# A change to a kernel

A Trainium2 kernel in Tile for eight cores. Each change is traced through the code before it is run; then its result is given, and at the end why.

## The inputs

From the reference program:

~~~python
kernel_name = 'mk_seq_postln_d1_jaxref_r8_7f47a7'
~~~

The reference program's inputs, by name, type and shape, before any split over the cores:

~~~text
L0_attn_x_BSE: bfloat16 [4, 1024, 128]
L0_attn_w_q: bfloat16 [128, 16, 64]
L0_attn_w_k: bfloat16 [128, 16, 64]
L0_attn_w_v: bfloat16 [128, 16, 64]
L0_attn_w_o: bfloat16 [128, 16, 64]
L0_ffn_W_exp: bfloat16 [128, 512]
L0_ffn_b_exp: bfloat16 [512]
L0_ffn_up_weights: bfloat16 [9, 256, 2, 2]
L0_ffn_up_bias: bfloat16 [512]
L0_ffn_down_weights: bfloat16 [9, 256, 2, 2]
L0_ffn_W_con: bfloat16 [512, 128]
L0_ffn_b_con: bfloat16 [128]
L0_ffn_down_bias: bfloat16 [128]
~~~

## The kernel

This version passes the check below. Lines that stand in the diff are not repeated here, as marked.

~~~python
# ... lines 1 to 23 stand in the diff
        sps = es.enter_context(tc.tile_pool(name="sps", bufs=2, space=PSUM))
        ops = es.enter_context(tc.tile_pool(name="ops", bufs=2, space=PSUM))
        mps = es.enter_context(tc.tile_pool(name="mps", bufs=2, space=PSUM))
# ... lines 27 to 361 stand in the diff
~~~

## The check

Each version is built for the chip and then run in the instruction-level simulator with its race detector on. The run must end, and the outputs must be finite and agree with the reference within bounds. A version can fail by a data race, a semaphore race, a deadlock, NaN or inf, wrong values, a read of memory that it has not written, or a refusal by the build. The simulator fills memory that was never written with NaN and refuses most reads of bytes that still belong to an earlier tile. Tile gives a tile its slot at its first write; tiles of one tag take their slots in the order in which the code first writes them, while other ready work may be reordered; a deadlock over slots is found when the kernel is built.

## Change 1, to the kernel above

~~~diff
--- before.py
+++ after.py
@@ -1,23 +1,23 @@
+from contextlib import ExitStack
 import concourse.bass as bass
 from concourse import mybir
 from concourse.masks import make_identity
 BF = mybir.dt.bfloat16
 F32 = mybir.dt.float32
+I32 = mybir.dt.int32
 ALU = mybir.AluOpType
 ACT = mybir.ActivationFunctionType
+AX = mybir.AxisListType
 PSUM = bass.MemoryType.PSUM
 EPS = 1e-5
+RG = [list(range(8))]
 def input_shard_spec():
     return {"L0_attn_x_BSE": (("core_a", "core_b"), None, None)}
 def kernel(tc, ins, outs):
     nc = tc.nc
     out = outs[0]
     x = ins["L0_attn_x_BSE"]
-    pid = nc.partition_id()
-    par = pid % 2
-    from contextlib import ExitStack
-    es = ExitStack()
-    with es:
+    with ExitStack() as es:
         cst = es.enter_context(tc.tile_pool(name="cst", bufs=1))
         wrk = es.enter_context(tc.tile_pool(name="wrk", bufs=3))
         ptp = es.enter_context(tc.tile_pool(name="ptp", bufs=4))
@@ -27,335 +27,373 @@
         def misc(name="misc", dt=F32):
             return mps.tile([128, 512] if dt == F32 else [128, 1024], dt, name=name, tag="misc")
         xk = cst.tile([128, 8, 128], BF, name="xk")
-        nc.sync.dma_start(out=xk[0:1, 0, :], in_=x[0, 0:1, :])
-        nc.sync.dma_start(out=xk[1:128, 0, :], in_=x[0, bass.ds(par, 127), :])
-        nc.sync.dma_start(out=xk[:, 1:8, :], in_=x[0, bass.ds(par + 127, 896), :].rearrange("(j p) d -> p j d", p=128))
-        wq = cst.tile([128, 1024], BF, name="wq")
-        wk = cst.tile([128, 1024], BF, name="wk")
-        wv = cst.tile([128, 1024], BF, name="wv")
-        wo = cst.tile([128, 1024], BF, name="wo")
-        nc.scalar.dma_start(out=wq[:], in_=ins["L0_attn_w_q"][:, :, :].rearrange("e h k -> e (h k)"))
-        nc.scalar.dma_start(out=wk[:], in_=ins["L0_attn_w_k"][:, :, :].rearrange("e h k -> e (h k)"))
-        nc.sync.dma_start(out=wv[:], in_=ins["L0_attn_w_v"][:, :, :].rearrange("e h k -> e (h k)"))
-        nc.sync.dma_start(out=wo[:], in_=ins["L0_attn_w_o"][:, :, :].rearrange("e h k -> e (h k)"))
-        wexp = cst.tile([128, 512], BF, name="wexp")
-        nc.sync.dma_start(out=wexp[:], in_=ins["L0_ffn_W_exp"][:, :])
-        wcon = cst.tile([128, 4, 128], BF, name="wcon")
-        nc.sync.dma_start(out=wcon[:], in_=ins["L0_ffn_W_con"][:, :].rearrange("(c p) d -> p c d", p=128))
-        bexp = cst.tile([128, 4], BF, name="bexp")
-        upb = cst.tile([128, 4], BF, name="upb")
-        with nc.allow_non_contiguous_dma(reason="small bias columns"):
-            nc.sync.dma_start(out=bexp[:], in_=ins["L0_ffn_b_exp"][:].rearrange("(c p) -> p c", p=128))
-            nc.sync.dma_start(out=upb[:], in_=ins["L0_ffn_up_bias"][:].rearrange("(c p) -> p c", p=128))
-        brow = cst.tile([128, 128], BF, name="brow")
-        nc.gpsimd.memset(brow[:], 0.0)
-        nc.sync.dma_start(out=brow[0:1, :], in_=ins["L0_ffn_b_con"][:].rearrange("(o d) -> o d", o=1))
-        nc.sync.dma_start(out=brow[1:2, :], in_=ins["L0_ffn_down_bias"][:].rearrange("(o d) -> o d", o=1))
-        wst = []
+        nc.sync.dma_start(out=xk[:, 0:2, :], in_=x[0, 0:256, :].rearrange("(j p) d -> p j d", p=128))
+        nc.sync.dma_start(out=xk[:, 2:8, :], in_=x[0, 256:1024, :].rearrange("(j p) d -> p j d", p=128))
+        pid = nc.partition_id()
+        par = pid % 2
+        chunk = pid // 2
+        other = chunk * 2 + (1 - par)
+        wq = cst.tile([128, 512], BF, name="wq")
+        wk = cst.tile([128, 512], BF, name="wk")
+        wv = cst.tile([128, 512], BF, name="wv")
+        wo = cst.tile([128, 512], BF, name="wo")
+        def load_heads(eng, dst, key):
+            eng.dma_start(out=dst[:].rearrange("e (h k) -> e h k", k=64), in_=ins[key][:, bass.ds(par * 8, 8), :])
+        load_heads(nc.scalar, wk, "L0_attn_w_k")
+        load_heads(nc.sync, wq, "L0_attn_w_q")
+        load_heads(nc.scalar, wv, "L0_attn_w_v")
+        load_heads(nc.sync, wo, "L0_attn_w_o")
+        ident = cst.tile([128, 128], BF, name="ident")
+        make_identity(nc, ident[:])
+        nc.scalar.preload_act_table(ACT.Exp)
+        va = cst.tile([128, 8, 8, 65], BF, name="va")
+        nc.gpsimd.memset(va[:, :, :, 64:65], 1.0)
         bw = [ins["L0_ffn_up_weights"], ins["L0_ffn_down_weights"]]
+        wst = [cst.tile([128, 2, 2 ** s * 4], BF, name=f"wst{s}") for s in range(7)]
         for s in range(7):
             r = 2 ** s
-            w = cst.tile([128, 2, 4, r * 4], BF, name=f"wst{s}")
+            n = 64 // r
             for side in range(2):
-                src = bw[side][s, :, :, :].rearrange("(c n w) a b -> n c (w a b)", c=4, w=r)
-                n = 64 // r
-                for c in range(4):
-                    srcc = src[:, c, :].unsqueeze(1).to_broadcast([n, 2 * r, 4 * r])
-                    nc.gpsimd.dma_start(out=w[:, side, c, :], in_=srcc)
-            wst.append(w)
+                src = bw[side][s, bass.ds(chunk * 64, 64), :, :].rearrange("(n w) a b -> n (w a b)", w=r)
+                nc.sync.dma_start(out=wst[s][:, side, :], in_=src.unsqueeze(1).to_broadcast([n, 2 * r, 4 * r]))
         w7 = cst.tile([128, 2, 2, 4], BF, name="w7")
         w8 = cst.tile([128, 2, 2, 4], BF, name="w8")
         for side in range(2):
-            nc.gpsimd.dma_start(out=w7[:, side, :, :], in_=bw[side][7, :, :, :].rearrange("(n p) a b -> p n (a b)", p=128))
-            nc.gpsimd.dma_start(out=w8[:, side, :, :], in_=bw[side][8, :, :, :].rearrange("(n p) a b -> p n (a b)", p=128))
-        ident = cst.tile([128, 128], BF, name="ident")
-        make_identity(nc, ident[:])
-        nhalf = cst.tile([128, 1], F32, name="nhalf")
+            nc.sync.dma_start(out=w7[:, side, :, :], in_=bw[side][7, :, :, :].rearrange("(n p) a b -> p n (a b)", p=128))
+            nc.sync.dma_start(out=w8[:, side, :, :], in_=bw[side][8, :, :, :].rearrange("(n p) a b -> p n (a b)", p=128))
+        wexp = cst.tile([128, 128], BF, name="wexp")
+        nc.sync.dma_start(out=wexp[:], in_=ins["L0_ffn_W_exp"][:, bass.ds(chunk * 128, 128)])
+        wcon = cst.tile([128, 4, 128], BF, name="wcon")
+        nc.sync.dma_start(out=wcon[:], in_=ins["L0_ffn_W_con"][:, :].rearrange("(c p) d -> p c d", p=128))
+        bexp = cst.tile([128, 1], BF, name="bexp")
+        upb = cst.tile([128, 4], BF, name="upb")
+        brow = cst.tile([2, 128], BF, name="brow")
+        with nc.allow_non_contiguous_dma(reason="small bias columns"):
+            nc.sync.dma_start(out=bexp[:], in_=ins["L0_ffn_b_exp"][bass.ds(chunk * 128, 128)].rearrange("(p o) -> p o", o=1))
+            nc.sync.dma_start(out=upb[:], in_=ins["L0_ffn_up_bias"][:].rearrange("(c p) -> p c", p=128))
+        nc.sync.dma_start(out=brow[0:1, :], in_=ins["L0_ffn_b_con"][:].rearrange("(o d) -> o d", o=1))
+        nc.sync.dma_start(out=brow[1:2, :], in_=ins["L0_ffn_down_bias"][:].rearrange("(o d) -> o d", o=1))
+        hident = cst.tile([128, 128], BF, name="hident")
+        nc.gpsimd.tensor_scalar(out=hident[:], in0=ident[:], scalar1=0.5, scalar2=None, op0=ALU.mult)
+        nhalf = cst.tile([128, 4], F32, name="nhalf")
         nc.gpsimd.memset(nhalf[:], -0.5)
-        ones2 = cst.tile([128, 128], BF, name="ones2")
-        nc.gpsimd.memset(ones2[:], 0.0)
-        nc.gpsimd.memset(ones2[0:2, :], 1.0)
-        zo = cst.tile([1, 2], F32, name="zo")
-        nc.gpsimd.memset(zo[:, 0:1], 0.0)
-        nc.gpsimd.memset(zo[:, 1:2], 1.0)
-        pz = cst.tile([1, 1], F32, name="pz")
-        nc.sync.dma_start(out=pz[:], in_=zo[0:1, bass.ds(par, 1)])
-        NPD = 3
-        pdiag = []
-        for i in range(NPD):
-            p = cst.tile([128, 4, 256], BF, name=f"pdiag{i}")
-            nc.vector.memset(p[:], 0.0)
-            pdiag.append(p)
-        va = cst.tile([128, 8, 16, 65], BF, name="va")
-        nc.gpsimd.memset(va[:, :, :, 64:65], 1.0)
-        nc.scalar.preload_act_table(ACT.Exp)
-        xkT = cst.tile([128, 1024], BF, name="xkT")
-        ps = misc("xtp", BF)
-        for j in range(8):
-            nc.tensor.transpose(ps[:, j * 128:(j + 1) * 128], xk[:, j, :], ident[:])
-        nc.vector.tensor_copy(xkT[:], ps[:])
-        xqT = cst.tile([128, 512], BF, name="xqT")
-        nc.vector.tensor_copy(xqT[:], xkT[:].rearrange("p (n two) -> p n two", two=2)[:, :, 1])
-        def wtrans(src, name, eng):
-            dst = cst.tile([128, 8, 128], BF, name=name)
-            ps = misc(name + "p", BF)
-            for j in range(8):
-                nc.tensor.transpose(ps[:, j * 128:(j + 1) * 128], src[:, j * 128:(j + 1) * 128], ident[:])
-            if eng == "a":
-                nc.scalar.copy(dst[:].rearrange("p a b -> p (a b)"), ps[:])
-            else:
-                nc.vector.tensor_copy(dst[:].rearrange("p a b -> p (a b)"), ps[:])
-            return dst
-        wqT = wtrans(wq, "wqT", "a")
-        wkT = wtrans(wk, "wkT", "v")
-        msb = cst.tile([128, 16, 128], BF, name="msb")
-        for g in range(4):
-            for hh in range(2):
-                ps = misc("mp")
-                for q in range(2):
-                    c = g * 2 + q
-                    nc.tensor.matmul(ps[:, q * 128:(q + 1) * 128], lhsT=wqT[hh * 64:hh * 64 + 64, c, :], rhs=wkT[hh * 64:hh * 64 + 64, c, :], start=True, stop=True)
-                dst = msb[:].rearrange("p (c two) e -> p c two e", two=2)[:, g * 2:g * 2 + 2, hh, :]
-                src = ps[:, 0:256].rearrange("p (c e) -> p c e", c=2)
-                if hh:
-                    nc.vector.tensor_copy(dst, src)
-                else:
-                    nc.scalar.copy(dst, src)
-        at = cst.tile([128, 4, 16, 128], BF, name="at")
-        def a_proj(h):
-            ps = misc("ap")
-            nc.tensor.matmul(ps[:], lhsT=msb[:, h, :], rhs=xqT[:], start=True, stop=True)
-            nc.vector.tensor_copy(at[:, :, h, :], ps[:].rearrange("p (t q) -> p t q", t=4))
-        def v_proj(j, hg, eng):
-            ps = misc("vp")
-            nc.tensor.matmul(ps[:, 0:256], lhsT=xkT[:, j * 128:(j + 1) * 128], rhs=wv[:, hg * 256:(hg + 1) * 256], start=True, stop=True)
-            dst = va[:, j, hg * 4:hg * 4 + 4, 0:64]
-            src = ps[:, 0:256].rearrange("p (h k) -> p h k", h=4)
+        ones2 = cst.tile([2, 128], BF, name="ones2")
+        nc.gpsimd.memset(ones2[:], 1.0)
+        xT = cst.tile([128, 1024], BF, name="xT")
+        qT = cst.tile([128, 4, 1024], BF, name="qT")
+        kT = cst.tile([128, 4, 1024], BF, name="kT")
+        def evac(eng, dst, src):
             if eng == "a":
                 nc.scalar.copy(dst, src)
             else:
                 nc.vector.tensor_copy(dst, src)
-        onb = {}
-        rall = cst.tile([128, 4, 16], F32, name="rall")
-        x1b = cst.tile([128, 4, 128], BF, name="x1b")
-        x1T = cst.tile([128, 512], BF, name="x1T")
-        woT_box = {}
-        def layer_norm(ps, dst, name):
-            st = wrk.tile([128, 6], F32, name=name + "st", tag="st")
-            mv = wrk.tile([128, 2], F32, name=name + "mv", tag="mv")
-            rs = wrk.tile([128, 1], F32, name=name + "rs", tag="rs")
-            nc.vector.bn_stats(out=st[:], in_=ps)
-            nc.vector.bn_aggr(out=mv[:], in_=st[:])
-            ve = wrk.tile([128, 1], F32, name=name + "ve", tag="ve")
-            nc.vector.tensor_scalar_add(ve[:], mv[:, 1:2], EPS)
-            nc.gpsimd.tensor_tensor(rs[:], ve[:], nhalf[:], op=ALU.pow)
-            nc.vector.tensor_scalar(out=dst, in0=ps, scalar1=mv[:, 0:1], scalar2=rs[:], op0=ALU.subtract, op1=ALU.mult)
+        def proj_x(t, eng):
+            ps = misc("xtp", BF)
+            for b in range(2):
+                nc.tensor.transpose(ps[:, b * 128:(b + 1) * 128], xk[:, 2 * t + b, :], ident[:])
+            evac(eng, xT[:, 256 * t:256 * t + 256], ps[:, 0:256])
+        def proj_qk(t, w, dst, hp0, n, eng):
+            ps = misc("qkp")
+            for i in range(n):
+                hp = hp0 + i
+                nc.tensor.matmul(ps[:, i * 256:(i + 1) * 256], lhsT=w[:, hp * 128:(hp + 1) * 128], rhs=xT[:, 256 * t:256 * t + 256], start=True, stop=True)
+            evac(eng, dst[:, hp0:hp0 + n, 256 * t:256 * t + 256], ps[:, 0:n * 256].rearrange("p (n q) -> p n q", n=n))
+        def proj_v(j, eng):
+            ps = misc("vp")
+            nc.tensor.matmul(ps[:], lhsT=xT[:, j * 128:(j + 1) * 128], rhs=wv[:], start=True, stop=True)
+            evac(eng, va[:, j, :, 0:64], ps[:].rearrange("p (h k) -> p h k", h=8))
+        woT = cst.tile([128, 4, 128], BF, name="woT")
+        def proj_wo():
+            ps = misc("wop", BF)
+            for c in range(4):
+                nc.tensor.transpose(ps[:, c * 128:(c + 1) * 128], wo[:, c * 128:(c + 1) * 128], ident[:])
+            nc.vector.tensor_copy(woT[:].rearrange("p a b -> p (a b)"), ps[:, 0:512])
+        def projections(t):
+            e = "v"
+            return [
+                lambda: proj_x(t, e),
+                lambda: proj_qk(t, wq, qT, 0, 2, e),
+                lambda: proj_qk(t, wk, kT, 0, 2, e),
+                lambda: proj_v(2 * t, e),
+                lambda: proj_v(2 * t + 1, e),
+                lambda: proj_qk(t, wq, qT, 2, 2, e),
+                lambda: proj_qk(t, wk, kT, 2, 2, e),
+            ]
         class Unit:
             pass
         units = []
-        for t in (3, 2, 1, 0):
-            for hg in range(4):
-                u = Unit()
-                u.t, u.hg, u.diag, u.first, u.last = t, hg, True, True, t == 0
-                units.append(u)
-                for jp in range(t):
+        for t in range(4):
+            for hp in range(4):
+                for jp in list(range(t)) + [None]:
                     u = Unit()
-                    u.t, u.hg, u.diag, u.jp, u.first, u.last = t, hg, False, jp, False, jp == t - 1
+                    u.t, u.hp, u.jp = t, hp, jp
+                    u.diag = jp is None
+                    u.first = (jp == 0) if t else True
+                    u.last = u.diag
                     units.append(u)
-        ndiag = [0]
         def s_mm(u):
-            t, hg = u.t, u.hg
+            t, hp = u.t, u.hp
             ps = sps.tile([128, 2, 512], F32, name="s", tag="s")
-            mv = at[:, t, hg * 4:hg * 4 + 4, :]
+            p = ptp.tile([128, 2, 512], BF, name="pt", tag="pt")
+            def mm(dst, hh, j, q0, n):
+                r0 = hh * 64
+                nc.tensor.matmul(dst, lhsT=kT[r0:r0 + 64, hp, j * 128:(j + 1) * 128], rhs=qT[r0:r0 + 64, hp, q0:q0 + n], start=True, stop=True, skip_group_check=True)
             if u.diag:
-                j0, j1 = 2 * t, 2 * t + 1
-                for b in range(2):
-                    pv = ps[:, b, 0:384].rearrange("p (h c) -> p h c", h=2)
-                    nc.tensor.matmul(pv[:, :, 64:192], lhsT=xkT[:, j0 * 128:(j0 + 1) * 128], rhs=mv[:, 2 * b:2 * b + 2, :], start=True, stop=True, skip_group_check=True)
-                for b in range(2):
-                    pv = ps[:, b, 0:384].rearrange("p (h c) -> p h c", h=2)
-                    nc.tensor.matmul(pv[:, :, 0:64], lhsT=xkT[:, j1 * 128:(j1 + 1) * 128], rhs=mv[:, 2 * b:2 * b + 2, 64:128], start=True, stop=True, skip_group_check=True)
-                p = pdiag[ndiag[0] % NPD]
-                ndiag[0] += 1
-                nc.scalar.activation(p[:].rearrange("p (b h) c -> p b h c", b=2)[:, :, :, 64:256], ps[:, :, 0:384].rearrange("p b (h c) -> p b h c", h=2), ACT.Exp, scale=0.125)
-                nc.gpsimd.affine_select(out=p[:, :, 64:192], in_=p[:, :, 64:192], pattern=[[0, 4], [0, 2], [2, 64]], compare_op=ALU.is_ge, fill=0.0, base=1, channel_multiplier=-1)
-                u.p = p
+                for hh in range(2):
+                    mm(ps[:, hh, 0:256], hh, 2 * t, 256 * t, 256)
+                for hh in range(2):
+                    mm(ps[:, hh, 256:384], hh, 2 * t + 1, 256 * t + 128, 128)
+                nc.scalar.activation(p[:, :, 0:384], ps[:, :, 0:384], ACT.Exp, scale=0.125)
+                pm = p[:].rearrange("p h (b q) -> p h b q", q=128)[:, :, 0::2, :]
+                nc.gpsimd.affine_select(out=pm, in_=pm, pattern=[[0, 2], [0, 2], [1, 128]], compare_op=ALU.is_ge, fill=0.0, base=0, channel_multiplier=-1)
             else:
                 for b in range(2):
-                    j = 2 * u.jp + b
-                    nc.tensor.matmul(ps[:, b, :], lhsT=xkT[:, j * 128:(j + 1) * 128], rhs=mv.rearrange("p h q -> p (h q)"), start=True, stop=True)
-                p = ptp.tile([128, 2, 4, 128], BF, name="pt", tag="pt")
-                nc.scalar.activation(p[:].rearrange("p b h q -> p b (h q)"), ps[:], ACT.Exp, scale=0.125)
-                u.p = p
+                    for hh in range(2):
+                        mm(ps[:, hh, b * 256:(b + 1) * 256], hh, 2 * u.jp + b, 256 * t, 256)
+                nc.scalar.activation(p[:], ps[:], ACT.Exp, scale=0.125)
+            u.p = p
+        rall = [cst.tile([128, 4, 2, 2], F32, name=f"rall{t}") for t in range(4)]
+        ot = [cst.tile([128, 4, 256], BF, name=f"ot{t}") for t in range(2)]
         obox = {}
         def av_mm(u):
-            t, hg = u.t, u.hg
+            t, hp = u.t, u.hp
             if u.first:
-                obox[(t, hg)] = ops.tile([128, 4, 65], F32, name="o", tag="o")
-            o = obox[(t, hg)]
-            for hh in range(4):
-                h = hg * 4 + hh
-                for b in range(2):
-                    if u.diag:
-                        j = 2 * t + b
-                        st = u.p[:, hh, 128:256] if b == 0 else u.p[:, hh, 0:128]
+                obox[(t, hp)] = ops.tile([128, 2, 2, 65], F32, name="o", tag="o")
+            o = obox[(t, hp)]
+            blocks = []
+            for hh in range(2):
+                if u.diag:
+                    blocks += [(0, hh, 2 * t, 0), (1, hh, 2 * t, 128), (1, hh, 2 * t + 1, 256)]
+                else:
+                    blocks += [(qt, hh, 2 * u.jp + b, b * 256 + qt * 128) for b in range(2) for qt in range(2)]
+            for i, (qt, hh, j, c0) in enumerate(blocks):
+                nc.tensor.matmul(o[:, qt, hh, :], lhsT=u.p[:, hh, c0:c0 + 128], rhs=va[:, j, 2 * hp + hh, :], start=(u.first and i == 0), stop=u.last, skip_group_check=True)
+            if u.last:
+                r = rall[t][:, hp, :, :]
+                nc.vector.reciprocal(r, o[:, :, :, 64])
+                on = wrk.tile([128, 2, 2, 64], BF, name="on", tag="on")
+                nc.vector.tensor_tensor(out=on[:], in0=o[:, :, :, 0:64], in1=r.unsqueeze(3).to_broadcast([128, 2, 2, 64]), op=ALU.mult)
+                u.on = on
+        def o_transpose(u):
+            ps = misc("otp", BF)
+            for qt in range(2):
+                nc.tensor.transpose(ps[:, qt * 128:(qt + 1) * 128], u.on[:, qt, :, :].rearrange("p h k -> p (h k)"), ident[:])
+            nc.vector.tensor_copy(ot[u.t % 2][:, u.hp, :], ps[:, 0:256])
+        ysend = [cst.tile([128, 130], BF, name=f"ysend{t}") for t in range(4)]
+        yrecv = [cst.tile([128, 8, 130], BF, name=f"yrecv{t}") for t in range(4)]
+        yown = [cst.tile([128, 128], F32, name=f"yown{t}") for t in range(4)]
+        pre = [cst.tile([128, 128], F32, name=f"pre{t}") for t in range(4)]
+        x1T = [cst.tile([128, 128], BF, name=f"x1T{t}") for t in range(4)]
+        of = [cst.tile([128, 128], BF, name=f"of{t}") for t in range(4)]
+        wsend = cst.tile([128, 260], BF, name="wsend")
+        wall = cst.tile([128, 8, 260], BF, name="wall")
+        every = [cst.tile([128, 8, 128], BF, name=f"every{t}") for t in range(4)]
+        def layer_norm(src, dst):
+            st = wrk.tile([128, 6], F32, name="st", tag="st")
+            mv = wrk.tile([128, 2], F32, name="mv", tag="mv")
+            rs = wrk.tile([128, 1], F32, name="rs", tag="rs")
+            ve = wrk.tile([128, 1], F32, name="ve", tag="ve")
+            nc.vector.bn_stats(out=st[:], in_=src)
+            nc.vector.bn_aggr(out=mv[:], in_=st[:])
+            nc.vector.tensor_scalar_add(ve[:], mv[:, 1:2], EPS)
+            nc.gpsimd.tensor_tensor(rs[:], ve[:], nhalf[:, 0:1], op=ALU.pow)
+            nc.vector.tensor_scalar(out=dst, in0=src, scalar1=mv[:, 0:1], scalar2=rs[:], op0=ALU.subtract, op1=ALU.mult)
+        with tc.collective(replica_groups=RG, shared_outs=[wall[:]] + [b[:] for b in yrecv] + [e[:] for e in every], sems=9) as cc:
+            def bcast(dst, src, k):
+                inc = cc.remote_dma_broadcast_einops(dst[:], src[:], remote_sem=cc.sems[k], repeat="R p f -> S p R f")
+                cc.wait_inc(cc.sems[k], inc, acquire=[dst[:]])
+            def finish_t(t):
+                y = misc("y")
+                for qt in range(2):
+                    yq = y[:, qt * 128:(qt + 1) * 128]
+                    nc.tensor.matmul(yq, lhsT=xT[:, 256 * t + 128 * qt:256 * t + 128 * qt + 128], rhs=hident[:], start=True, stop=False)
+                    for hp in range(4):
+                        nc.tensor.matmul(yq, lhsT=ot[t % 2][:, hp, qt * 128:(qt + 1) * 128], rhs=woT[:, hp, :], start=False, stop=(hp == 3))
+                nc.vector.tensor_copy(ysend[t][:, 0:128], y[:, bass.ds((1 - par) * 128, 128)])
+                rf = rall[t][:].rearrange("p a b c -> p (a b c)")
+                g1 = wrk.tile([128, 16], F32, name="g1", tag="g1")
+                g2 = wrk.tile([128, 16], F32, name="g2", tag="g2")
+                nc.vector.tensor_scalar(out=g1[:], in0=rf, scalar1=1e-30, scalar2=None, op0=ALU.is_ge)
+                nc.vector.scalar_tensor_tensor(out=g2[:], in0=rf, scalar=1e30, in1=g1[:], op0=ALU.is_le, op1=ALU.mult)
+                nc.vector.memset(ysend[t][:, 129:130], 0.0)
+                nc.vector.tensor_reduce(out=ysend[t][:, 128:129], in_=g2[:], axis=AX.X, op=ALU.min)
+                bcast(yrecv[t], ysend[t], t)
+                nc.vector.tensor_copy(yown[t][:], y[:, bass.ds(par * 128, 128)])
+            def recv_t(t):
+                nc.vector.tensor_tensor(out=pre[t][:], in0=yown[t][:], in1=yrecv[t][:, bass.ds(other, 1), 0:128].rearrange("p o d -> p (o d)"), op=ALU.add)
+            def norm1(t):
+                x1b = wrk.tile([128, 128], BF, name="x1b", tag="x1b")
+                layer_norm(pre[t][:], x1b[:])
+                ps = misc("x1p", BF)
+                nc.tensor.transpose(ps[:, 0:128], x1b[:], ident[:])
+                nc.vector.tensor_copy(x1T[t][:], ps[:, 0:128])
+            kk = cst.tile([128, 2, 2, 2, 2, 2], F32, name="kk")
+            prep = {}
+            def ffn_prep_pool():
+                eng = nc.gpsimd
+                m1 = cst.tile([128, 7], F32, name="m1")
+                m0 = cst.tile([128, 7], F32, name="m0")
+                idx = cst.tile([128, 1], I32, name="idx")
+                nc.gpsimd.iota(idx[:], pattern=[[0, 1]], base=0, channel_multiplier=1)
+                ib = cst.tile([128, 7], I32, name="ib")
+                for s in range(7):
+                    nc.vector.tensor_scalar(out=ib[:, s:s + 1], in0=idx[:], scalar1=s, scalar2=1, op0=ALU.logical_shift_right, op1=ALU.bitwise_and)
+                nc.vector.tensor_copy(m1[:], ib[:])
+                nc.vector.tensor_scalar(out=m0[:], in0=m1[:], scalar1=-1.0, scalar2=1.0, op0=ALU.mult, op1=ALU.add)
+                yield
+                tcur = None
+                for s in range(7):
+                    r = 2 ** s
+                    w4 = wst[s][:].rearrange("p a (w o i) -> p a o w i", o=2, i=2)
+                    sel = cst.tile([128, 2, 2, r], F32, name=f"sel{s}")
+                    sel1 = cst.tile([128, 2, 2, r], F32, name=f"selb{s}")
+                    eng.tensor_scalar(out=sel[:], in0=w4[:, :, :, :, 0], scalar1=m0[:, s:s + 1], scalar2=None, op0=ALU.mult)
+                    eng.tensor_scalar(out=sel1[:], in0=w4[:, :, :, :, 1], scalar1=m1[:, s:s + 1], scalar2=None, op0=ALU.mult)
+                    yield
+                    eng.tensor_tensor(sel[:], sel[:], sel1[:], op=ALU.add)
+                    if tcur is None:
+                        tcur = sel[:].rearrange("p a o w -> p a (o w)")
                     else:
-                        j = 2 * u.jp + b
-                        st = u.p[:, b, hh, :]
-                    nc.tensor.matmul(o[:, hh, :], lhsT=st, rhs=va[:, j, h, :], start=(u.first and hh == 0 and b == 0), stop=(u.last and b == 1), skip_group_check=True)
-            if u.last:
-                finish_o(t, hg, o)
-        ot = cst.tile([128, 2, 8, 128], BF, name="ot")
-        def finish_o(t, hg, o):
-            if hg == 0:
-                onb[t] = wrk.tile([128, 1024], BF, name="on", tag="on")
-            on = onb[t]
-            r = rall[:, t, hg * 4:hg * 4 + 4]
-            nc.vector.reciprocal(r, o[:, :, 64])
-            nc.vector.tensor_tensor(out=on[:, hg * 256:(hg + 1) * 256].rearrange("p (h k) -> p h k", h=4), in0=o[:, :, 0:64], in1=r.unsqueeze(2).to_broadcast([128, 4, 64]), op=ALU.mult)
-        def finish_t1(t):
-            on = onb[t]
-            ps = misc("otp", BF)
-            for c in range(8):
-                nc.tensor.transpose(ps[:, c * 128:(c + 1) * 128], on[:, c * 128:(c + 1) * 128], ident[:])
-            nc.vector.tensor_copy(ot[:, t % 2, :, :].rearrange("p c q -> p (c q)"), ps[:])
-            y = misc("y")
-            nc.tensor.matmul(y[:, 0:128], lhsT=xqT[:, t * 128:(t + 1) * 128], rhs=ident[:], start=True, stop=False)
-            for c in range(8):
-                nc.tensor.matmul(y[:, 0:128], lhsT=ot[:, t % 2, c, :], rhs=woT_box["w"][:, c, :], start=False, stop=(c == 7))
-            layer_norm(y[:, 0:128], x1b[:, t, :], "l1")
-            ps = misc("x1p", BF)
-            nc.tensor.transpose(ps[:, 0:128], x1b[:, t, :], ident[:])
-            nc.vector.tensor_copy(x1T[:, t * 128:(t + 1) * 128], ps[:, 0:128])
-        kk = cst.tile([128, 2, 2, 2, 2, 2], F32, name="kk")
-        prep = {}
-        def ffn_prep_pool():
-            eng = nc.gpsimd
-            m1 = cst.tile([128, 7], F32, name="m1")
-            m0 = cst.tile([128, 7], F32, name="m0")
-            idx = cst.tile([128, 1], mybir.dt.int32, name="idx")
-            nc.gpsimd.iota(idx[:], pattern=[[0, 1]], base=0, channel_multiplier=1)
-            ib = cst.tile([128, 7], mybir.dt.int32, name="ib")
-            for s in range(7):
-                nc.vector.tensor_scalar(out=ib[:, s:s + 1], in0=idx[:], scalar1=s, scalar2=1, op0=ALU.logical_shift_right, op1=ALU.bitwise_and)
-            nc.vector.tensor_copy(m1[:], ib[:])
-            nc.vector.tensor_scalar(out=m0[:], in0=m1[:], scalar1=-1.0, scalar2=1.0, op0=ALU.mult, op1=ALU.add)
-            tcur = None
-            for s in range(7):
-                r = 2 ** s
-                wv5 = wst[s][:].rearrange("p a c (w o i) -> p (a c) w o i", o=2, i=2)
-                sel = cst.tile([128, 8, 2, r], F32, name=f"sel{s}")
-                sel1 = cst.tile([128, 8, 2, r], F32, name=f"selb{s}")
-                for o in range(2):
-                    eng.tensor_scalar(out=sel[:, :, o, :], in0=wv5[:, :, :, o, 0], scalar1=m0[:, s:s + 1], scalar2=None, op0=ALU.mult)
-                    eng.tensor_scalar(out=sel1[:, :, o, :], in0=wv5[:, :, :, o, 1], scalar1=m1[:, s:s + 1], scalar2=None, op0=ALU.mult)
-                eng.tensor_tensor(sel[:], sel[:], sel1[:], op=ALU.add)
-                if tcur is None:
-                    tcur = sel[:].rearrange("p a o w -> p a (o w)")
-                else:
-                    tn = cst.tile([128, 8, 2, r], BF if s == 6 else F32, name=f"tn{s}")
-                    for o in range(2):
-                        eng.tensor_tensor(tn[:, :, o, :], tcur, sel[:, :, o, :], op=ALU.mult)
-                    tcur = tn[:].rearrange("p a o w -> p a (o w)")
-            prep["M"] = tcur
-            for side in range(2):
-                for o8 in range(2):
-                    for o7 in range(2):
-                        for i8 in range(2):
-                            nc.vector.tensor_scalar(out=kk[:, side, o8, o7, i8, :], in0=w7[:, side, i8, o7 * 2:o7 * 2 + 2], scalar1=w8[:, side, o7, o8 * 2 + i8:o8 * 2 + i8 + 1], scalar2=None, op0=ALU.mult)
-        wup = cst.tile([128, 512], BF, name="wup")
-        wdn = cst.tile([128, 4, 128], BF, name="wdn")
-        bup = cst.tile([128, 4], F32, name="bup")
-        def ffn_prep_pe():
-            M = prep["M"]
-            wet = cst.tile([128, 4, 129], BF, name="wet")
-            ps = misc("wet", BF)
-            for c in range(4):
-                nc.tensor.transpose(ps[:, c * 128:(c + 1) * 128], wexp[:, c * 128:(c + 1) * 128], ident[:])
-            nc.vector.tensor_copy(wet[:, :, 0:128], ps[:, 0:512].rearrange("p (c d) -> p c d", c=4))
-            nc.vector.tensor_copy(wet[:, :, 128], bexp[:])
-            ysb = cst.tile([128, 4, 128], BF, name="ysb")
-            yb = cst.tile([128, 4], F32, name="yb")
-            for half in range(2):
+                        tn = cst.tile([128, 2, 2, r], BF if s == 6 else F32, name=f"tn{s}")
+                        for o in range(2):
+                            eng.tensor_tensor(tn[:, :, o, :], tcur, sel[:, :, o, :], op=ALU.mult)
+                        tcur = tn[:].rearrange("p a o w -> p a (o w)")
+                    yield
+                prep["M"] = tcur
+            def ffn_prep_local():
+                M = prep["M"]
+                for side in range(2):
+                    for o8 in range(2):
+                        a7 = w7[:, side, :, :].rearrange("p i8 (o7 i7) -> p o7 i8 i7", o7=2)
+                        a8 = w8[:, side, :, o8 * 2:o8 * 2 + 2].unsqueeze(3).to_broadcast([128, 2, 2, 2])
+                        nc.vector.tensor_tensor(out=kk[:, side, o8, :, :, :], in0=a7, in1=a8, op=ALU.mult)
+                wet = cst.tile([128, 129], BF, name="wet")
+                ps = misc("wet", BF)
+                nc.tensor.transpose(ps[:, 0:128], wexp[:], ident[:])
+                nc.vector.tensor_copy(wet[:, 0:128], ps[:, 0:128])
+                nc.vector.tensor_copy(wet[:, 128:129], bexp[:])
+                mT = cst.tile([128, 128], BF, name="mT")
+                ps = misc("mTp", BF)
+                nc.tensor.transpose(ps[:, 0:128], M[:, 1, :], ident[:])
+                nc.vector.tensor_copy(mT[:], ps[:, 0:128])
+                kc = cst.tile([128, 4], F32, name="kc")
+                kv = kk[:].rearrange("p a b c d e -> p a (b c) (d e)")
+                nc.vector.tensor_copy(kc[:].unsqueeze(2), kv[:, 1, :, bass.ds(chunk, 1)])
+                xa = cst.tile([128, 128], F32, name="xa")
+                xb = cst.tile([128, 128], BF, name="xb")
+                nc.vector.tensor_scalar(out=xa[:], in0=wcon[:, 0, :], scalar1=kc[:, 0:1], scalar2=None, op0=ALU.mult)
+                for co in range(1, 4):
+                    dst = xb if co == 3 else xa
+                    nc.vector.scalar_tensor_tensor(out=dst[:], in0=wcon[:, co, :], scalar=kc[:, co:co + 1], in1=xa[:], op0=ALU.mult, op1=ALU.add)
                 ps = misc("yp")
-                for q in range(2):
-                    c = half * 2 + q
-                    nc.tensor.matmul(ps[:, q * 129:(q + 1) * 129], lhsT=M[:, c, :], rhs=wet[:, c, :], start=True, stop=True, skip_group_check=True)
-                pv = ps[:, 0:258].rearrange("p (c d) -> p c d", c=2)
-                nc.vector.tensor_copy(ysb[:, half * 2:half * 2 + 2, :], pv[:, :, 0:128])
-                nc.vector.tensor_copy(yb[:, half * 2:half * 2 + 2], pv[:, :, 128])
-            mT = cst.tile([128, 4, 128], BF, name="mT")
-            ps = misc("mT", BF)
-            for c in range(4):
-                nc.tensor.transpose(ps[:, c * 128:(c + 1) * 128], M[:, 4 + c, :], ident[:])
-            nc.vector.tensor_copy(mT[:].rearrange("p c d -> p (c d)"), ps[:, 0:512])
-            kv = kk[:].rearrange("p a b c d e -> p a (b c) (d e)")
-            dg = cst.tile([128, 2, 16, 128], BF, name="dg")
-            for side in range(2):
+                nc.tensor.matmul(ps[:, 0:129], lhsT=M[:, 0, :], rhs=wet[:], start=True, stop=True, skip_group_check=True)
+                nc.tensor.matmul(ps[:, 130:258], lhsT=mT[:], rhs=xb[:], start=True, stop=True, skip_group_check=True)
+                nc.vector.memset(wsend[:], 0.0)
+                nc.vector.tensor_copy(wsend[:, 0:129], ps[:, 0:129])
+                nc.vector.tensor_copy(wsend[:, 130:258], ps[:, 130:258])
+                bcast(wall, wsend, 4)
+            wup = cst.tile([128, 512], BF, name="wup")
+            bup = cst.tile([128, 4], F32, name="bup")
+            dg = cst.tile([128, 16, 128], BF, name="dg")
+            def ffn_prep_dg(co):
+                kv = kk[:].rearrange("p a b c d e -> p a (b c) (d e)")
+                for ci in range(4):
+                    nc.vector.tensor_scalar(out=dg[:, co * 4 + ci, :], in0=ident[:], scalar1=kv[:, 0, co, ci:ci + 1], scalar2=None, op0=ALU.mult)
+            def ffn_prep_all():
+                kv = kk[:].rearrange("p a b c d e -> p a (b c) (d e)")
+                wpair = wall[:].rearrange("p (c two) f -> p c two f", two=2)[:, :, 0, :]
+                ps = misc("wupp")
                 for co in range(4):
                     for ci in range(4):
-                        nc.vector.tensor_scalar(out=dg[:, side, co * 4 + ci, :], in0=ident[:], scalar1=kv[:, side, co, ci:ci + 1], scalar2=None, op0=ALU.mult)
-            ps = misc("wupp")
-            for co in range(4):
-                for ci in range(4):
-                    nc.tensor.matmul(ps[:, co * 128:(co + 1) * 128], lhsT=ysb[:, ci, :], rhs=dg[:, 0, co * 4 + ci, :], start=(ci == 0), stop=(ci == 3))
-            nc.vector.tensor_copy(wup[:], ps[:])
-            tb = cst.tile([128, 4, 4], F32, name="tb")
-            nc.vector.tensor_tensor(out=tb[:], in0=kv[:, 0, :, :], in1=yb[:].unsqueeze(1).to_broadcast([128, 4, 4]), op=ALU.mult)
-            tb2 = cst.tile([128, 4], F32, name="tb2")
-            nc.vector.reduce_sum(out=tb2[:], in_=tb[:], axis=mybir.AxisListType.X)
-            nc.vector.tensor_tensor(out=bup[:], in0=tb2[:], in1=upb[:], op=ALU.add)
-            xsb = cst.tile([128, 4, 128], BF, name="xsb")
-            ps = misc("xp")
-            for ci in range(4):
-                for co in range(4):
-                    nc.tensor.matmul(ps[:, ci * 128:(ci + 1) * 128], lhsT=dg[:, 1, co * 4 + ci, :], rhs=wcon[:, co, :], start=(co == 0), stop=(co == 3))
-            nc.vector.tensor_copy(xsb[:].rearrange("p c d -> p (c d)"), ps[:])
-            ps = misc("wdnp")
-            for c in range(4):
-                nc.tensor.matmul(ps[:, c * 128:(c + 1) * 128], lhsT=mT[:, c, :], rhs=xsb[:, c, :], start=True, stop=True)
-            nc.vector.tensor_copy(wdn[:].rearrange("p c d -> p (c d)"), ps[:])
-        ffn_prep_pool()
-        LAG = 2
-        for i in range(len(units) + LAG):
-            if i < len(units):
-                u = units[i]
-                if u.t == 3 and u.first:
-                    for hh in range(4):
-                        a_proj(u.hg * 4 + hh)
-                s_mm(u)
-                if u.t == 3 and u.first:
-                    for j in range(8):
-                        v_proj(j, u.hg, "a" if (j % 2 and u.hg == 0) else "v")
-                    nc.vector.tensor_scalar(out=va[0:1, 0, u.hg * 4:u.hg * 4 + 4, :], in0=va[0:1, 0, u.hg * 4:u.hg * 4 + 4, :], scalar1=pz[:], scalar2=None, op0=ALU.mult)
-            if i >= LAG:
-                u = units[i - LAG]
-                av_mm(u)
-                if u.last and u.hg == 3:
-                    if u.t == 3:
-                        woT_box["w"] = wtrans(wo, "woT", "v")
-                    finish_t1(u.t)
-                    if u.t == 2:
-                        ffn_prep_pe()
-        g = cst.tile([128, 4, 512], BF, name="g")
-        for b in range(4):
-            ps = misc("up")
-            nc.tensor.matmul(ps[:], lhsT=wup[:, b * 128:(b + 1) * 128], rhs=x1T[:], start=True, stop=True)
-            nc.scalar.activation(g[:, b, :], ps[:], ACT.Gelu, bias=bup[:, b:b + 1])
-        of = cst.tile([128, 4, 128], BF, name="of")
-        for t in range(4):
-            z = misc("z")
-            nc.tensor.matmul(z[:, 0:128], lhsT=ones2[:], rhs=brow[:], start=True, stop=False)
-            nc.tensor.matmul(z[:, 0:128], lhsT=x1T[:, t * 128:(t + 1) * 128], rhs=ident[:], start=False, stop=False)
-            for b in range(4):
-                nc.tensor.matmul(z[:, 0:128], lhsT=g[:, b, t * 128:(t + 1) * 128], rhs=wdn[:, b, :], start=False, stop=(b == 3))
-            layer_norm(z[:, 0:128], of[:, t, :], "l2")
-        every = cst.tile([128, 8, 512], BF, name="every")
-        with tc.collective(replica_groups=[list(range(8))], shared_outs=[every[:]], sems=1) as cc:
-            (recv,) = cc.sems
-            inc = cc.remote_dma_broadcast_einops(every[:], of[:].rearrange("p t d -> p (t d)"), remote_sem=recv, repeat="R p f -> S p R f")
-            cc.wait_inc(recv, inc, acquire=[every[:]])
-        ov = out[:, :, :].rearrange("b (t q two) d -> b two q t d", t=4, two=2)
-        for r in range(8):
-            eng = nc.sync if r % 2 else nc.scalar
-            eng.dma_start(out=ov[r // 2, r % 2], in_=every[:, r, :].rearrange("p (t d) -> p t d", t=4))
+                        nc.tensor.matmul(ps[:, co * 128:(co + 1) * 128], lhsT=wall[:, 2 * ci, 0:128], rhs=dg[:, co * 4 + ci, :], start=(ci == 0), stop=(ci == 3))
+                nc.vector.tensor_copy(wup[:], ps[:])
+                tb = cst.tile([128, 4, 4], F32, name="tb")
+                nc.vector.tensor_tensor(out=tb[:], in0=kv[:, 0, :, :], in1=wpair[:, :, 128].unsqueeze(1).to_broadcast([128, 4, 4]), op=ALU.mult)
+                tb2 = cst.tile([128, 4], F32, name="tb2")
+                nc.vector.reduce_sum(out=tb2[:], in_=tb[:], axis=AX.X)
+                nc.vector.tensor_tensor(out=bup[:], in0=tb2[:], in1=upb[:], op=ALU.add)
+            def ffn(tiles):
+                n = len(tiles)
+                g = wrk.tile([128, 4, n * 128], BF, name=f"g{n}", tag=f"g{n}", bufs=1)
+                for b in range(4):
+                    ps = misc("up")
+                    for i, t in enumerate(tiles):
+                        nc.tensor.matmul(ps[:, i * 128:(i + 1) * 128], lhsT=wup[:, b * 128:(b + 1) * 128], rhs=x1T[t][:], start=True, stop=True, skip_group_check=True)
+                    nc.scalar.activation(g[:, b, :], ps[:, 0:n * 128], ACT.Gelu, bias=bup[:, b:b + 1])
+                for i, t in enumerate(tiles):
+                    z = misc("z")
+                    nc.tensor.matmul(z[:, 0:128], lhsT=ones2[:], rhs=brow[:], start=True, stop=False)
+                    nc.tensor.matmul(z[:, 0:128], lhsT=x1T[t][:], rhs=ident[:], start=False, stop=False)
+                    for b in range(4):
+                        nc.tensor.matmul(z[:, 0:128], lhsT=g[:, b, i * 128:(i + 1) * 128], rhs=wall[:, 2 * b, 130:258], start=False, stop=(b == 3))
+                    layer_norm(z[:, 0:128], of[t][:])
+            def ship(t):
+                bcast(every[t], of[t], 5 + t)
+                ov = out[:, :, :].rearrange("b (t two p) d -> t two p b d", t=4, two=2)
+                for two in range(2):
+                    eng = nc.sync if two else nc.scalar
+                    eng.dma_start(out=ov[t, two], in_=every[t][:].rearrange("p (b two) d -> p two b d", two=2)[:, two])
+            proj_x(0, "v")
+            proj_qk(0, wk, kT, 0, 1, "v")
+            proj_qk(0, wq, qT, 0, 1, "a")
+            fill = [
+                lambda: proj_qk(0, wq, qT, 1, 1, "a"),
+                lambda: proj_qk(0, wk, kT, 1, 1, "v"),
+                lambda: proj_v(0, "v"),
+                lambda: proj_v(1, "a"),
+                lambda: proj_qk(0, wq, qT, 2, 2, "v"),
+                lambda: proj_qk(0, wk, kT, 2, 2, "v"),
+            ]
+            gen = ffn_prep_pool()
+            extra = {}
+            LAG = 2
+            for i in range(len(units) + LAG + 1):
+                if i < len(units):
+                    u = units[i]
+                    if u.hp == 0 and (u.first or u.t == 0):
+                        if u.t == 0:
+                            s_mm(u)
+                            for f in fill:
+                                f()
+                            fill = projections(1)
+                        else:
+                            for f in fill:
+                                f()
+                            fill = projections(u.t + 1) if u.t < 3 else []
+                            s_mm(u)
+                    else:
+                        s_mm(u)
+                    for _ in range(2 if u.t < 2 else 1):
+                        if fill:
+                            fill.pop(0)()
+                    if u.t == 1 and u.hp == 0 and u.first:
+                        proj_wo()
+                if i >= 1:
+                    next(gen, None)
+                if i >= LAG and i - LAG < len(units):
+                    av_mm(units[i - LAG])
+                if i >= LAG + 1:
+                    u = units[i - LAG - 1]
+                    if u.last:
+                        o_transpose(u)
+                        if u.hp == 3:
+                            finish_t(u.t)
+                        elif u.hp == 1 and u.t > 0:
+                            recv_t(u.t - 1)
+                            norm1(u.t - 1)
+                        if u.t == 1 and u.hp == 3:
+                            for _ in gen:
+                                pass
+                            ffn_prep_local()
+                        if u.t == 2:
+                            ffn_prep_dg(u.hp)
+                        if u.t == 3 and u.hp == 0:
+                            ffn_prep_all()
+            nc.scalar.preload_act_table(ACT.Gelu)
+            ffn([0, 1, 2])
+            recv_t(3)
+            norm1(3)
+            for t in range(3):
+                ship(t)
+            ffn([3])
+            ship(3)
~~~

### Trace

1. Hunks in order.
- Header: `I32`, `AX`, `RG` added; `with ExitStack() as es`. `pid` moves below the x loads.
- Inputs: `xk` becomes an unshifted [128,8,128] load; `wq/wk/wv/wo` shrink to 8 heads by `par`; `wst` and `wexp` shrink to one quarter by `chunk`; `brow` and `ones2` become two rows; `pz`, `pdiag` and `zo` go.
- Attention: explicit `qT/kT` projections, 256-row query tiles, head pairs; tags `s`, `o`, `misc`, `pt`, `on`.
- Exchange: `yrecv`, `wall`, `every` as shared outputs, semaphores 0 to 8.
- FFN: weights are built per chunk, exchanged, then used; the output is shipped per tile.

2. PSUM space. `sps` holds two tiles of [128,2,512] fp32, 4 banks; `ops` holds two tiles of 260 fp32 (1040 bytes, one bank each), 2 banks; `mps` holds 2. The total is 8 of 8 banks, so it fits.

3. Does the split still compute full attention? Rank r has `par = r%2`, `chunk = r//2`, and loads heads `par*8` to `par*8+7`. `y` adds x through `hident` (0.5) on each of the two ranks, so the pair sums to x plus all 16 heads. The rank sends half `(1 - par) * 128` and keeps `par * 128`. `other = chunk*2 + (1-par)`: rank 0 reads slot 1, rank 5 reads slot 4, rank 7 reads slot 6. Slot 1 holds rank 1's half 0, which is what rank 0 keeps. The indices agree and stay within 0..7.

4. Score tiles. Head hh uses row strip 64*hh and writes `ps[:, hh, ...]`, so each row tile has its own bank. The Trainium skill's PSUM page says two row tiles must not write one bank at once; bank hh only ever receives strip hh within a tile, and a reused slot waits for the exponential. In the diagonal case columns 0:256 hold key block 2t, and 256:384 hold block 2t+1 for the second query block. The select touches blocks 0 and 2 with q - k >= 0, so columns 128:256 remain whole. Columns 384:512 of `p` stay unwritten; are they read? The offsets are 0, 128 and 256, each 128 wide, so the last read ends at 384. Closed.

5. Accumulation in `o`. Only `u.first and i == 0` starts. That clears the bank's bits; the other three (qt, hh) columns then find clear bits and overwrite. For t=0 the diagonal unit is first and last. For t=1 `jp=0` is first; `None == 0` is false, so the diagonal accumulates. For t=3 the units are jp 0, 1, 2 and None. `y` runs its qt=0 group to its stop before qt=1 starts, so the second clear costs nothing.

6. Producer order. Before unit 0: `proj_x(0)` and pair 0 of kT and qT. `s_mm(0)` follows, then fill writes the other pairs and va 0 and 1. `av_mm` begins at i=2. projections(1) has 7 entries; four t=0 units pop two each, so 7 are done by i=3. t=1 has 8 units for projections(2); t=2 has 12 for projections(3). `proj_wo` runs at i=4; `finish_t(0)` comes at i=6 (unit 3 plus 3). `va[..., 64:65]` is set to one over all blocks. `norm1(0..2)` runs in t=1, 2, 3 at hp 1, and `norm1(3)` runs before `ffn([3])`. Every read has its writer earlier.

7. FFN weights. At s=0 `sel` is [128,2,2,1], giving `tcur` [128,2,2]; at s=1 r=2 matches. At s=6 `tn` is [128,2,2,64], flattened to [128,2,128]. For `kk`, the old form is w7[i8, o7*2+i7]*w8[o7, o8*2+i8]; the new a7 has order (o7,i8,i7) and a8 has (o7,i8) broadcast, which is equal. `kc` takes kv[1, co, chunk], and `xb` is the sum over co of kc*wcon, which the old diagonal matmul produced. `wall[:, 2*ci]` comes from the rank with chunk ci. `ffn_prep_dg` runs for hp 0..3 in t=2, after `ffn_prep_local` (t=1, hp=3), and `ffn_prep_all` follows in t=3. All 16 diagonals exist.

8. Bytes sent. `ysend` columns 0:128, 128 and 129 are all written; `wsend` is cleared whole, then filled; `of[t]` is whole. No NaN travels.

9. Semaphores. `bcast` uses k = t, 4 and 5+t, so 0..3, 4 and 5..8: nine indices, each used once, with `sems=9`. No wait can be met by another transfer. Destinations are distinct tiles, written once, with `acquire=[dst[:]]` before the reads. Could waits form a cycle? Every rank sends k before waiting on k, in the same order. `y` keeps its misc slot until `yown`, but its release needs no later message. Closed.

10. Operand legality. GpSimd work uses SBUF only (`sel`, `tn`, `hident`, `pow`). Reads of `y` at a register offset are on VectorE; 128 fp32 stays element-aligned. `tensor_reduce` with `op=ALU.min` into bf16 `ysend`: is this a low-precision accumulation? Min over 0/1 values does not accumulate; whether the builder's check distinguishes that is not printed. `tb2` is fp32. The two-row `ones2`/`brow` matmul starts at partition 0, as do the following matmuls in the same bank, and both tiles' rows are written.

11. Output. `ov[t, two]` is [p, b, d] for row t*256 + two*128 + p; `every[t]` slot 2b+two is that half. Agreement is exact; one added rounding is bf16 on a partial sum, small beside a normalised output.

12. Forecast: no certain fault is found. The riskiest new access is the partner read of `yrecv` at `other`, closed by `cc.wait_inc(cc.sems[k], inc, acquire=[dst[:]])` with a semaphore of its own. The bf16 min reduction and the register-offset forms leave some build risk.

Verdict before the run: it passes the check (chance of passing: 73 in 100).

### Result

The version was refused by the build.

~~~text
AssertionError: In a pool, same tags must have the same bufs, align_bytes and offset, but bufs 1 != 3 or align_bytes 32 != 32 or offset None != None for g1
~~~

## Trying a fix

The message names tag `g1` of one pool and two buffer counts, 1 and 3; its other pairs, `align_bytes` 32 and 32 and `offset` None and None, agree. `wrk` is opened with `bufs=3`. In `finish_t`, `g1 = wrk.tile([128, 16], F32, name="g1", tag="g1")` inherits that 3. In `ffn`, the new line builds its tag as `f"g{n}"` with `bufs=1`. `ffn([0, 1, 2])` yields `g3`, which nobody else uses. `ffn([3])` has n equal to 1, yields `g1` and asks for 1 buffer where 3 stand. That formatted tag sets the fault off. The repair can give the Gelu result a tag of its own. Renaming there mends every n at once, `g2` included, and leaves both buffer counts as intended. No other printed tag mixes counts.

~~~diff
--- before.py
+++ after.py
@@ -315,5 +315,5 @@
             def ffn(tiles):
                 n = len(tiles)
-                g = wrk.tile([128, 4, n * 128], BF, name=f"g{n}", tag=f"g{n}", bufs=1)
+                g = wrk.tile([128, 4, n * 128], BF, name=f"gelu{n}", tag=f"gelu{n}", bufs=1)
                 for b in range(4):
                     ps = misc("up")
~~~

The tags become `gelu3` and `gelu1`, each requested once with one buffer, while `g1` and `g2` keep three. The added slots are small: `gelu1` takes 1024 bytes per partition and `gelu3` takes 3072, the same as before for the latter. PSUM stays at 8 banks. The build stopped at the last `ffn` call, so nearly all tracing is past; what remains is `ship(3)`, scheduling, the collective's ordering and the values. Chance of passing: 82 in 100.

The patched version passed the check.

The run confirms that separate tags cure the refusal and that nothing else in the version fails this check; the patched version was not run on a chip. The patch adds no order, gives up no overlap and keeps the whole change. The forecast's "what remains is `ship(3)`" is too short: the refused allocation is the second line of `ffn`, so the matmuls, Gelu and `layer_norm` of `ffn([3])` were also untraced. No other place needs mending.

## Why change 1 failed

The rule comes from the message: within one pool, equal tags must have equal `bufs`, `align_bytes` and `offset`. A request without a `bufs` argument carries the count of its pool. The earlier kernel had no such clash: its `g` came from `cst` under a fixed name, and its `wrk` held no scratch tiles for a range test on `rall`.

On a chip. The build refuses this version, so no program exists and nothing reaches a chip.

The trace in hindsight. No step went through the tags of `wrk`. Step 1 listed `s`, `o`, `misc`, `pt` and `on`, and left out `st`, `mv`, `rs`, `ve`, `x1b`, `g1`, `g2` and `f"g{n}"`. Step 2 counted only the PSUM pools. No step expanded the formatted tag over the two printed calls of `ffn`.

The verdict that the version passes was false. Step 12 placed the build risk in the min reduction and the register-offset forms. The patched version keeps both and passed, so neither was a fault for this check.

To carry over. When a change adds tiles to a pool, expand every formatted tag for every call and compare each result with all other tags of the same pool. Requests that share a tag must agree in `align_bytes`, in `offset` and in the `bufs` that each carries or inherits.
